# A change to a kernel

A Trainium2 kernel in raw Bass. Each change is traced through the code before it is run; then its result is given, and at the end why.

## The inputs

From the reference program:

~~~python
kernel_name = 'mk_adj_resnorm_d1_adj_r2_537992'
_drawn_inputs = setup_inputs
def setup_inputs(seed: int=0):
    np.random.seed(seed)
    _w = jnp.asarray
    def _rec_inputs():
        import jax
        import jax.numpy as jnp
        _gk = jax.random.key(seed)
        x = -0.0002422 + 1 * jax.random.normal(jax.random.fold_in(_gk, 1), (128, 128, 512), jnp.float32)
        _a = jax.random.bernoulli(jax.random.fold_in(_gk, 2), 0.125, (128, 128, 128))
        adj = _a.astype(jnp.int32)
        return (x, adj)
    x, adj = _rec_inputs()
    def _L0_gnn_setup():
        import jax, jax.numpy as jnp
        import numpy as np
        IN_DIM = 512
        OUT_DIM = 512
        BATCH = 128
        NUM_OBJS = 100
        key = jax.random.key(seed)
        k1, k2, k3, k4, k5 = jax.random.split(key, 5)
        stdv = 1.0 / np.sqrt(OUT_DIM)
        feature = jax.random.normal(k1, (BATCH, NUM_OBJS, IN_DIM), dtype=jnp.float32)
        graph = jax.random.randint(k2, (BATCH, NUM_OBJS, NUM_OBJS), 0, 2, dtype=jnp.int32)
        weight = jax.random.uniform(k3, (IN_DIM, OUT_DIM), dtype=jnp.float32, minval=-stdv, maxval=stdv)
        wq = jax.random.uniform(k4, (IN_DIM, OUT_DIM), dtype=jnp.float32, minval=-stdv, maxval=stdv)
        wk = jax.random.uniform(k5, (IN_DIM, OUT_DIM), dtype=jnp.float32, minval=-stdv, maxval=stdv)
        return {'feature': feature, 'graph': graph, 'weight': weight, 'wq': wq, 'wk': wk}
    _L0_gnn_all = _L0_gnn_setup()
    _L0_gnn_in = {k: v for k, v in _L0_gnn_all.items() if k in ('weight', 'wq', 'wk')}
    del _L0_gnn_all
    return {'x': x, 'adj': adj, 'L0_gnn_weight': _L0_gnn_in['weight'], 'L0_gnn_wq': _L0_gnn_in['wq'], 'L0_gnn_wk': _L0_gnn_in['wk']}
def setup_inputs(seed=0):
    import zlib
    import numpy as np
    out = dict(_drawn_inputs(seed))
    spreads = {}
    factors = {}
    for name, (base, spread) in spreads.items():
        noise = np.random.default_rng([zlib.crc32(name.encode()), seed]).standard_normal(out[name].shape)
        drawn = base * np.exp(spread * noise) if base else spread * noise
        out[name] = jnp.asarray(drawn.astype(out[name].dtype))
    for name, factor in factors.items():
        out[name] = (out[name] * factor).astype(out[name].dtype)
    return out
~~~

## The kernel

This version passes the check below. Parts that the changes do not touch are left out, as marked.

~~~python
from contextlib import ExitStack
import concourse.bass as bass
from concourse import mybir
F32 = mybir.dt.float32
F32R = mybir.dt.float32r
BF16 = mybir.dt.bfloat16
I32 = mybir.dt.int32
ALU = mybir.AluOpType
ACT = mybir.ActivationFunctionType
AX_X = mybir.AxisListType.X
P = 128
BANK = 512
HALF = 256
EPS = 1e-5
WARM_UP = 16
A11, A12, A22, S1, S2, S3, S4 = range(7)
# ... lines 17 to 19 left out
FIRST = 2
A21 = S4
WHOLE = 8
def graph_attention_layernorm(nc, xt, x, adjt, w, wqt, wkt, out):
    pairs = xt.shape[0]
    nodes, d = x.shape[1], x.shape[2]
    chunks = d // P
# ... lines 27 to 31 left out
    with ctx:
        def sb(name, shape, dt=F32, to=ctx):
            return to.enter_context(nc.sbuf_tensor(name, shape, dt))
        def sem(name):
            return ctx.enter_context(nc.semaphore(name))
        m_hi, m_lo = sb("m_hi", [P, 7, 2, HALF], F32R), sb("m_lo", [P, 7, 2, HALF], F32R)
        wy_hi, wy_lo = sb("wy_hi", [P, 4, 2, BANK], F32R), sb("wy_lo", [P, 4, 2, BANK], F32R)
        wr_hi, wr_lo = sb("wr_hi", [P, 3, 2, HALF], F32R), sb("wr_lo", [P, 3, 2, HALF], F32R)
# ... lines 40 to 52 left out
        with ExitStack() as setup:
            wq_hi, wq_lo = sb("wq_hi", [P, chunks, d], F32R, setup), sb("wq_lo", [P, chunks, d], F32R, setup)
            wk_hi, wk_lo = sb("wk_hi", [P, chunks, d], F32R, setup), sb("wk_lo", [P, chunks, d], F32R, setup)
            wqt_raw, wkt_raw = sb("wqt_raw", [P, chunks, d], F32, setup), sb("wkt_raw", [P, chunks, d], F32, setup)
            mt = sb("mt", [P, 4, 2, HALF], F32, setup)
            w_raw = sb("w_raw", [P, chunks, d], F32, setup)
            wt = sb("wt", [P, 4, 2, HALF], F32, setup)
        early_raw = [t[:, :, :].rearrange("p a (b c) -> p (a b) c", b=2) for t in (wqt_raw, wkt_raw)]
        xo_hi = [xo_hi0, sb("xo_hi1", [P, 7, 2, HALF], F32R)]
        xo_lo = [xo_lo0, sb("xo_lo1", [P, 7, 2, HALF], F32R)]
        v_hi = [sb(f"v_hi{s}", [P, 2 * d], F32R) for s in range(2)]
        v_lo = [sb(f"v_lo{s}", [P, 2 * d], F32R) for s in range(2)]
        x_in = [sb(f"x_in{s}", [P, 2, d]) for s in range(2)]
# ... lines 66 to 77 stand in the diff
        attended = bank[6:8]
        m_at = (0, 6)
        m_bank = [bank[m_at[i // 2] + i % 2] for i in range(chunks)]
        first_banks = (y_a, y_b), (v_c, y_c)
        def each_chunk(t, blocks):
            return t[:, blocks, :, :].rearrange("p k c n -> p c k n")
        def block_of(t, h, g):
            return t[:, 2 * h - 2:2 * h, (g - 1) * HALF:g * HALF]
# ... lines 86 to 91 left out
        def raw_of(r, k):
            if isinstance(r, int) and r * 4 + k in (2, 3):
                return early_raw[k % 2]
            return raw[k % 2]
        def each_pair(t):
            return t.rearrange("p (a b) -> p a b" if len(t.shape) == 2 else "p n (a b) -> p n a b", b=P)
# ... lines 98 to 104 stand in the diff
        stored = [sem(f"stored{s}") for s in range(4)]
        m_done, y_done, v_done, attn_done = sem("m_done"), sem("y_done"), sem("v_done"), sem("attn_done")
        half_set, zeros_set = sem("half_set"), sem("zeros_set")
        wqk_hi_done, wqk_split = sem("wqk_hi_done"), sem("wqk_split")
        m_copied, m_hi_done, m_split = sem("m_copied"), sem("m_hi_done"), sem("m_split")
        first_x_hi = [sem(f"first_x_hi{s}") for s in range(2)]
        first_x_lo = [sem(f"first_x_lo{s}") for s in range(2)]
        first_y_done, first_y_hi, first_y_lo = sem("first_y_done"), sem("first_y_hi"), sem("first_y_lo")
        first_v_done, first_v_hi, first_v_lo = sem("first_v_done"), sem("first_v_hi"), sem("first_v_lo")
        mt_done = sem("mt_done")
        wt_done, w_hi_done, wt_hi_done = sem("wt_done"), sem("w_hi_done"), sem("wt_hi_done")
        w_split, wt_split = sem("w_split"), sem("wt_split")
        x_hi_done = [sem(f"x_hi_done{s}") for s in range(2)]
        y_s1, y_c11_hi, y_c11_copied, y_hi_done = sem("y_s1"), sem("y_c11_hi"), sem("y_c11_copied"), sem("y_hi_done")
        v_s1, v_c11_hi, v_rest_hi, alpha_copied = sem("v_s1"), sem("v_c11_hi"), sem("v_rest_hi"), sem("alpha_copied")
        exp_done, p_hi_done, squared, normalised = sem("exp_done"), sem("p_hi_done"), sem("squared"), sem("normalised")
        x_lo_a = [sem(f"x_lo_a{s}") for s in range(2)]
        y_u2, y_u3, y_c22, y_c21, y_c12, y_c11_lo = (
            sem("y_u2"), sem("y_u3"), sem("y_c22"), sem("y_c21"), sem("y_c12"), sem("y_c11_lo"))
        v_u2, v_u3, v_c22, v_c21, v_c12, v_c11_lo, v_rest_lo = (
            sem("v_u2"), sem("v_u3"), sem("v_c22"), sem("v_c21"), sem("v_c12"), sem("v_c11_lo"), sem("v_rest_lo"))
        y_d_second, y_dc21_lo = sem("y_d_second"), sem("y_dc21_lo")
        alpha_added, masked_done, max_done, inv_done, p_lo_done = (
            sem("alpha_added"), sem("masked_done"), sem("max_done"), sem("inv_done"), sem("p_lo_done"))
        residual_done, mean_done, var_done = sem("residual_done"), sem("mean_done"), sem("var_done")
        x_sums = [sem(f"x_sums{s}") for s in range(2)]
        x_lo_s = [sem(f"x_lo_s{s}") for s in range(2)]
        y_d_first, y_lo_done = sem("y_d_first"), sem("y_lo_done")
        kept_done, rstd_done, offset_done = sem("kept_done"), sem("rstd_done"), sem("offset_done")
# ... lines 134 to 136 left out
        def there(r, k):
            return not isinstance(r, int) or 0 <= 4 * r + k < pairs
# ... lines 139 to 142 left out
        def _(sp):
            def load_raw(r, k):
                sp.dma_start(raw_of(r, k)[:, 0:4, :], xt[r * 4 + k, :, :, :]).then_inc(raw_loaded[k % 2], 16)
            def next_raw(r, k):
                sp.wait_ge(x_lo_a[k % 2], (r * 2 + k // 2 - 1) * 2)
                sp.wait_ge(x_lo_s[k % 2], (r * 2 + k // 2 - 1) * 2)
                load_raw(r, k)
            def half(r, k):
                q = r * 4 + k
                if there(r, k + 2):
                    if there(r, k):
                        sp.wait_ge(kept_done, q + 1)
                    sp.dma_start(adj_in[k % 2][:, :, :], adjt[q + 2, :, :, :]).then_inc(adj_loaded[k % 2], 16)
                if k % 2 == 0 and seven(r, k) and there(r, k + 5):
                    next_raw(r, k + 5)
                if there(r, k - 2):
                    sp.wait_ge(normalised, q - 1)
                    s = (k - 2) % 4
                    sp.dma_start(out_q[q - 2, :, :, :], x_in[s][:, :, :]).then_inc(stored[s], 16)
                if there(r, k + 1):
                    s = (k + 1) % 4
                    if there(r, k - 3):
                        sp.wait_ge(stored[s], (r + (k + 1) // 4) * 16)
                    elif q == 1:
                        sp.wait_ge(w_split, W_PARTS)
                        sp.wait_ge(wt_split, WT_PARTS)
                    sp.dma_start(x_in[s][:, :, :], x_q[q + 1, :, :, :]).then_inc(x_loaded[s], 16)
                if k % 2 == 0 and there(r, k) and there(r, k + 6):
                    next_raw(r, k + 6)
            for o in range(chunks):
# ... lines 173 to 191 stand in the diff
            half(-1, 3)
            for k in range(4):
                half(0, k)
            with sp.Fori(1, rounds - 2) as r:
                for k in range(4):
                    half(r, k)
            for k in range(4):
                half(rounds - 2, k)
            for k in range(4):
                half(rounds - 1, k)
            half(rounds, 0)
            for b in range(2):
                sp.wait_ge(normalised, pairs + b)
                sp.dma_start(out_q[pairs - 1, :, b, :], x_in[3][:, b, :]).then_inc(stored[3], 16)
            for s in range(4):
                sp.wait_ge(stored[s], rounds * 16 + (16 if s == 3 else 0))
        @block.tensor
        def _(pe):
            def product(to, left, right, opens):
                (l_hi, l_lo), (r_hi, r_lo) = left, right
                for c in range(2):
                    for n, (lt, rt) in enumerate([(l_hi, r_hi), (l_hi, r_lo), (l_lo, r_hi)]):
                        last = nc.tensor.matmul(to, lt[:, c, :], rt[:, c, :], start=opens and c == n == 0,
                                                stop=c == 1 and n == 2, skip_group_check=not opens)
                return last
            def y_product(k, j, s, to, opens=False):
                cols = slice(j * P, (j + 1) * P)
                return product(to[:, 0:HALF], (m_hi[:, k, :, cols], m_lo[:, k, :, cols]),
                               (xo_hi[s][:, k, :, :], xo_lo[s][:, k, :, :]), opens).then_inc(y_done, 1)
            def v_product(k, slot, s, to, opens=False):
                nodes_of = slice(slot * P, (slot + 1) * P)
                left = xo_hi[s][:, k, :, nodes_of], xo_lo[s][:, k, :, nodes_of]
                if k in (A11, A12, A22, S1):
                    cols = slice(slot * P, slot * P + HALF + P)
# ... lines 226 to 229 left out
            def whole_y(k, j, right, to, opens=False):
                cols = slice(j * P, (j + 1) * P)
# ... lines 232 to 235 left out
            def whole_v(k, beside, slot, to, alpha, opens=False):
                nodes_of = slice(slot * P, (slot + 1) * P)
                left = xo_hi[0][:, k, :, nodes_of], xo_lo[0][:, k, :, nodes_of]
                cols = slice(slot * P, slot * P + HALF + P) if alpha else slice(P, P + HALF)
                return product(to, left, (wy_hi[:, beside, :, cols], wy_lo[:, beside, :, cols]), opens
                               ).then_inc(first_v_done, 1)
            def first_step(j):
                one, other = first_banks[j]
                if j == 0:
                    for pp in range(2):
                        pe.wait_ge(first_x_lo[pp], 2)
                    pe.wait_ge(m_split, M_NTH[A11])
# ... lines 248 to 251 left out
                if j == 0:
                    for pp in range(2):
                        pe.wait_ge(first_x_lo[pp], 3)
                    pe.wait_ge(m_split, M_NTH[A12])
                whole_y(A12, j, 1, one)
                if j == 0:
                    pe.wait_ge(m_split, M_NTH[S4])
                whole_y(S4, j, 1, other)
            def first_half(k):
                u, j, slot = k + 2, k, k
                with_alpha = slice(0, HALF + P)
                left, right = slice(0, HALF), slice(HALF, BANK)
# ... lines 264 to 266 left out
                            pe.wait_ge(first_y_lo, free)
                        pe.wait_ge(m_split, M_NTH[product_of])
                    y_product(product_of, j, 1, to, opens)
                if k == 0:
                    pe.wait_ge(x_lo_a[1], 1)
                else:
# ... lines 273 to 279 stand in the diff
                whole_v(A21, S1, slot, v_c[:, with_alpha], True, opens=True)
                if k == 0:
                    pe.wait_ge(x_lo_s[1], 1)
                else:
                    pe.wait_ge(y_c21, 1)
                y(S2, y_b, 2, opens=True)
                if k == 0:
                    pe.wait_ge(mt_done, 4)
                else:
                    pe.wait_ge(first_v_lo, 3)
                whole_v(A11, S1, slot, v_b[:, left], False, opens=True)
                whole_v(A11, A11, slot, v_a[:, with_alpha], True, opens=True)
                if k == 1:
                    pe.wait_ge(y_c12, 1)
                y(S1, y_c, 4, opens=True)
# ... lines 295 to 300 stand in the diff
                pe.wait_ge(y_s1, k + 1)
                y(A12, y_a, 0)
                whole_v(A12, A22, slot, v_b[:, left], False)
                if k == 1:
                    attend(0, 0)
                pe.wait_ge(y_u3, k + 1)
                y(A22, y_b, 0)
                whole_v(A12, A12, slot, v_a[:, with_alpha], True)
                if k == 0:
                    pe.wait_ge(x_lo_s[1], 2)
# ... lines 311 to 313 left out
            def half(r, k):
                q = r * 4 + k
                u = q + 2
                n, m = q - FIRST, u - FIRST
# ... lines 318 to 321 left out
                has_v, has_y = there(r, k), there(r, k + 2)
                after_v = seven(r, k - 1)
                if has_v:
                    pe.wait_ge(y_c11_lo, n - slot + 2)
                    if slot == 1:
                        pe.wait_ge(y_lo_done, group * 3 + 2)
# ... lines 328 to 334 stand in the diff
                if has_y:
                    if j == 0:
                        pe.wait_ge(x_lo_a[1], next_group * 2 + 1)
                    pe.wait_ge(y_c11_lo, m)
                    y_product(A11, j, s_next, y_a, opens=True)
                if has_v:
                    if after_v:
# ... lines 342 to 347 stand in the diff
                    if j == 0:
                        pe.wait_ge(x_lo_s[1], next_group * 2 + 1)
                    pe.wait_ge(y_c21, m)
                    y_product(S2, j, s_next, y_b, opens=True)
                if has_v:
                    if after_v:
                        pe.wait_ge(v_c12, n)
                    else:
                        pe.wait_ge(wt_split, 2)
# ... lines 357 to 373 left out
                if has_y:
                    if j == 0:
                        pe.wait_ge(x_lo_a[1], next_group * 2 + 2)
# ... lines 377 to 380 left out
                if has_v:
                    if not after_v:
                        pe.wait_ge(wt_split, 3)
# ... lines 384 to 391 left out
                if has_y:
                    if j == 0:
                        pe.wait_ge(x_lo_s[1], next_group * 2 + 2)
                    pe.wait_ge(y_c22, m + 1)
                    y_product(S4, j, s_next, y_c)
            def attend(r, k):
# ... lines 398 to 400 left out
                if seven(r, k):
                    pe.wait_ge(v_c11_lo, q - FIRST + 1)
                    pe.wait_ge(v_rest_lo, q - FIRST + 1)
                else:
                    pe.wait_ge(first_v_lo, 3 * (q + 1))
                if there(r, k - 1):
                    pe.wait_ge(residual_done, q * 2)
                for b in range(2):
                    cols = slice(b * d, (b + 1) * d)
                    terms = [(p_hi, v_hi[s]), (p_hi, v_lo[s]), (p_lo, v_hi[s])]
                    for n, (p, v) in enumerate(terms):
                        last = nc.tensor.matmul(attended[b], p[:, b, :], v[:, cols], start=n == 0, stop=n == 2)
                    last.then_inc(attn_done, 1)
# ... lines 414 to 434 stand in the diff
            for k in range(2):
                first_half(k)
            for k in range(2, 4):
                half(0, k)
            with pe.Fori(1, rounds - 2) as r:
                for k in range(4):
                    half(r, k)
            for k in range(4):
                half(rounds - 2, k)
# ... lines 444 to 447 left out
        def _(act):
            def free_of(r, k, whole, nth):
                q = r * 4 + k
                if seven(r, k - 4):
                    act.wait_ge(v_done, (q - 4 - FIRST) * EACH + NTH[nth])
                elif there(r, k - 4) and whole:
                    act.wait_ge(first_v_done, (q - 4) * WHOLE + whole)
# ... lines 455 to 466 left out
            def x_hi_a2(r, k):
                s, pp = k // 2 % 2, k % 2
                free_of(r, k, WHOLE, A22)
                nc.scalar.copy(xo_hi[s][:, A12:S1, :, pp * P:(pp + 1) * P],
                               raw_of(r, k)[:, 2:4, :].rearrange("p k (c n) -> p k c n", c=2)).then_inc(x_hi_done[pp], 1)
# ... lines 472 to 531 left out
            def exponent(r, k):
# ... lines 533 to 536 left out
                for b in range(2):
                    last = nc.scalar.activation(expd[:, b, :], masked[:, b, :], ACT.Exp, bias=neg_max[:, b:b + 1],
                                                accum_out=row_sum[:, b:b + 1])
                last.then_inc(exp_done, 1)
            def p_high(r, k):
                q = r * 4 + k
                act.wait_ge(inv_done, q + 1)
                if there(r, k - 1):
                    act.wait_ge(attn_done, q * 2)
                for b in range(2):
                    last = nc.scalar.activation(p_hi[:, b, :], expd[:, b, :], ACT.Identity, scale=row_inv[:, b:b + 1])
                last.then_inc(p_hi_done, 1)
            def square(r, k):
# ... lines 550 to 555 left out
                for b in range(2):
                    last = nc.scalar.activation(squares[:, b, :], x_in[s][:, b, :], ACT.Square, bias=neg_mean[t][:, b:b + 1],
                                                accum_out=square_sum[t][:, b:b + 1])
                last.then_inc(squared, 1)
            def normalise(r, k):
                q, s, t = r * 4 + k, k % 4, k % 2
                act.wait_ge(offset_done, q + 1)
                for b in range(2):
                    last = nc.scalar.activation(x_in[s][:, b, :], x_in[s][:, b, :], ACT.Identity,
                                                bias=offset[t][:, b:b + 1], scale=rstd[t][:, b:b + 1])
                last.then_inc(normalised, 1)
            def half(r, k):
                j = k % 2
                if seven(r, k - 1) and there(r, k):
                    v_rest(r, k - 1)
                if there(r, k):
                    v_s1_copy(r, k)
                if j == 0 and there(r, k):
                    y_hi_c12(r, k + 1)
                if there(r, k + 2):
                    y_s1_copy(r, k + 2)
                if there(r, k + 4):
                    x_hi_a11(r, k + 4)
                if there(r, k - 1):
                    exponent(r, k - 1)
                    if not there(r, k):
                        v_rest(r, k - 1)
                if there(r, k):
                    copy_alpha(r, k)
                if there(r, k - 1):
                    p_high(r, k - 1)
                if j == 1 and there(r, k + 1):
                    y_hi_first_slot(r, k + 1)
                if there(r, k - 2):
                    square(r, k - 2)
                if there(r, k + 4):
                    x_hi_s123(r, k + 4)
                if there(r, k):
                    v_c11(r, k)
                if there(r, k + 2):
                    y_c11(r, k + 2)
                if there(r, k - 2):
                    normalise(r, k - 2)
                if there(r, k + 4):
                    x_hi_a2(r, k + 4)
                if j == 1 and there(r, k + 1):
                    y_hi_second_slot(r, k + 1)
                if j == 1 and there(r, k + 2):
                    y_hi_d_c21(r, k + 2)
                if there(r, k + 4):
                    x_hi_s4(r, k + 4)
# ... lines 607 to 617 left out
            def w_hi_pair(places, h):
                nc.scalar.copy(wy_hi[:, places, :, P:P + HALF],
                               w_raw[:, 2 * h - 2:2 * h, :].rearrange("p c (g b) -> p g c b", g=2)).then_inc(w_hi_done, 1)
# ... lines 621 to 625 left out
            def m_hi_sum(k, nth):
                act.wait_ge(mt_done, nth)
                nc.scalar.copy(m_hi[:, k, :, :], mt[:, k - A22, :, :]).then_inc(m_hi_done, 1)
            def first_y(j, n, places):
                act.wait_ge(first_y_done, 4 * j + 3 + n)
                nc.scalar.copy(both_slots(wy_hi[:, places, j, :]),
                               first_banks[j][n].rearrange("p (k a b) -> p k a b", k=2, b=P)).then_inc(first_y_hi, 1)
            def w_t_hi(k):
                nc.scalar.copy(wy_hi[:, k, :, P:P + HALF], wt[:, k - A22, :, :]).then_inc(wt_hi_done, 1)
            def first_v_c22(q):
                act.wait_ge(first_v_done, q * WHOLE + 5)
                nc.scalar.copy(v_hi[q][:, 3 * HALF:2 * d], v_cols(v_c, q)).then_inc(first_v_hi, 1)
            def first_v_c11(q):
                act.wait_ge(first_v_done, q * WHOLE + 7)
                nc.scalar.copy(v_hi[q][:, 0:HALF], v_cols(v_a, q)).then_inc(first_v_hi, 1)
            def first_v_c12_c21(q):
                act.wait_ge(first_v_done, q * WHOLE + 8)
                nc.scalar.copy(v_hi[q][:, HALF:3 * HALF], v_b).then_inc(first_v_hi, 1)
            c11_c21, c12_c22 = slice(A11, S1 + 1, S1 - A11), slice(A12, A22 + 1)
            for o in range(chunks):
                wqk_hi(o)
            for pp in range(2):
                act.wait_ge(raw_loaded[pp], 16)
                first_x(pp, slice(A11, A11 + 1), slice(1, 2))
# ... lines 650 to 688 stand in the diff
            y_s1_copy(0, 3)
# ... lines 690 to 697 stand in the diff
            y_c11(0, 3)
            act.wait_ge(first_v_done, WHOLE + 6)
            w_t_hi(A22)
            first_v_c11(1)
            y_hi_second_slot(0, 2)
            first_v_c12_c21(1)
            x_hi_a2(0, 5)
# ... lines 705 to 730 left out
        def _(dve):
            def low(lo, whole, hi):
                return nc.vector.tensor_tensor(lo, whole, hi.bitcast(F32), ALU.subtract)
            def add(to, one, other):
                return nc.vector.tensor_tensor(to, one, other, ALU.add)
            def x_lo_part(r, k, k0, k1, nth, done):
                s, pp = k // 2 % 2, k % 2
                n = slice(pp * P, (pp + 1) * P)
                dve.wait_ge(x_hi_done[pp], (r * 2 + k // 2 - 1) * 4 + nth)
                low(xo_lo[s][:, k0:k1, :, n], raw_of(r, k)[:, k0 + 1:k1 + 1, :].rearrange("p k (c n) -> p k c n", c=2),
                    xo_hi[s][:, k0:k1, :, n]).then_inc(done[pp], 1)
            def y_u2_add(r, k):
                m, j = r * 4 + k - FIRST, k % 2
                dve.wait_ge(y_s1, m + 1)
                dve.wait_ge(y_done, m * EACH + NTH[S2])
                add(yt[j][:, 1, :], y_b[:, 0:HALF], yt[j][:, 3, :]).then_inc(y_u2, 1)
            def y_u3_c22(r, k):
                m, j = r * 4 + k - FIRST, k % 2
                dve.wait_ge(y_done, m * EACH + NTH[S3])
                add(yt[j][:, 2, :], y_b[:, 0:HALF], yt[j][:, 3, :]).then_inc(y_u3, 1)
                dve.wait_ge(y_u3, m + 1)
                add(yt[j][:, 2, :], y_c[:, 0:HALF], yt[j][:, 2, :]).then_inc(y_c22, 1)
# ... lines 753 to 798 left out
            def keep(b, alpha, t):
                return nc.vector.scalar_tensor_tensor(out=masked[:, b, :], in0=alpha, scalar=0.0, in1=kept[t][:, b, :],
                                                      op0=ALU.max, op1=ALU.mult)
# ... lines 802 to 830 left out
            def p_low(r, k):
                q = r * 4 + k
                dve.wait_ge(p_hi_done, q + 1)
                for b in range(2):
                    last = nc.vector.scalar_tensor_tensor(out=p_lo[:, b, :], in0=expd[:, b, :], scalar=row_inv[:, b:b + 1],
                                                          in1=p_hi[:, b, :].bitcast(F32), op0=ALU.mult, op1=ALU.subtract)
                last.then_inc(p_lo_done, 1)
# ... lines 838 to 852 left out
            def half(r, k):
# ... lines 854 to 856 left out
                    y_c12_add(r, k + 1)
                if there(r, k):
                    v_u2_add(r, k)
                if there(r, k + 2):
                    y_u2_add(r, k + 2)
                if there(r, k - 1):
# ... lines 863 to 872 stand in the diff
                    variance(r, k - 2)
                if there(r, k + 2):
                    y_u3_c22(r, k + 2)
                if there(r, k):
                    mask_first(r, k)
# ... lines 878 to 899 left out
            def wqk_lo(o):
                for n, (lo, whole, hi) in enumerate([(wq_lo, wqt_raw, wq_hi), (wk_lo, wkt_raw, wk_hi)]):
                    dve.wait_ge(wqk_hi_done, 2 * o + n + 1)
                    low(lo[:, o, :], whole[:, o, :], hi[:, o, :]).then_inc(wqk_split, 1)
            def m_sum(k, one, other):
                nc.vector.tensor_tensor(mt[:, k, :, :], one, other, ALU.subtract).then_inc(mt_done, 1)
            def first_x(pp, places, blocks, nth):
                n = slice(pp * P, (pp + 1) * P)
                dve.wait_ge(first_x_hi[pp], nth)
                low(xo_lo[0][:, places, :, n], raw[pp][:, blocks, :].rearrange("p k (c n) -> p k c n", c=2),
                    xo_hi[0][:, places, :, n]).then_inc(first_x_lo[pp], 1)
            def w_lo_pair(places, h):
                dve.wait_ge(w_hi_done, h)
                low(wy_lo[:, places, :, P:P + HALF], w_raw[:, 2 * h - 2:2 * h, :].rearrange("p c (g b) -> p g c b", g=2),
                    wy_hi[:, places, :, P:P + HALF]).then_inc(w_split, 1)
            def m_lo_of(k, whole, nth):
                dve.wait_ge(m_hi_done, nth)
                low(m_lo[:, k, :, :], whole, m_hi[:, k, :, :]).then_inc(m_split, 1)
            def first_y(j, n, places):
                dve.wait_ge(first_y_hi, 2 * j + n + 1)
                low(both_slots(wy_lo[:, places, j, :]), first_banks[j][n].rearrange("p (k a b) -> p k a b", k=2, b=P),
                    both_slots(wy_hi[:, places, j, :])).then_inc(first_y_lo, 1)
# ... lines 922 to 927 stand in the diff
                low(v_lo[q][:, 3 * HALF:2 * d], v_cols(v_c, q), v_hi[q][:, 3 * HALF:2 * d]).then_inc(first_v_lo, 1)
            def first_v_c11(q):
                dve.wait_ge(first_v_hi, 3 * q + 2)
                keep(0, alpha_cols(v_a, q), q).then_inc(masked_done, 1)
                low(v_lo[q][:, 0:HALF], v_cols(v_a, q), v_hi[q][:, 0:HALF]).then_inc(first_v_lo, 1)
# ... lines 933 to 938 stand in the diff
                wqk_lo(o)
            for pp in range(2):
                first_x(pp, slice(A11, A11 + 1), slice(1, 2), 1)
# ... lines 942 to 949 stand in the diff
            m_sum(m_t1, mt[:, m_t3, :, :], m_block(1, 1))
            m_lo_of(A12, m_block(2, 1), 2)
# ... lines 952 to 993 stand in the diff
            residual(0, 0)
# ... lines 995 to 1000 stand in the diff
            for k in range(2, 4):
                half(0, k)
            with dve.Fori(1, rounds - 2) as r:
                for k in range(4):
                    half(r, k)
            for k in range(4):
                half(rounds - 2, k)
            for k in range(4):
                half(rounds - 1, k)
            half(rounds, 0)
# ... lines 1011 to 1015 left out
        def _(pool):
            def low(lo, whole, hi):
                return nc.gpsimd.tensor_tensor(lo, whole, hi.bitcast(F32), ALU.subtract)
            def s1_s3(r, k):
                pp, t = k % 2, raw_of(r, k)
                pool.wait_ge(raw_loaded[pp], (r * 2 + k // 2 + 1) * 16)
                nc.gpsimd.tensor_tensor(t[:, 4, :], t[:, 0, :], t[:, 3, :], ALU.add).then_inc(x_sums[pp], 1)
                nc.gpsimd.tensor_tensor(t[:, 6, :], t[:, 1, :], t[:, 0, :], ALU.subtract).then_inc(x_sums[pp], 1)
            def s2_s4(r, k):
                pp, t = k % 2, raw_of(r, k)
                pool.wait_ge(x_sums[pp], (r * 2 + k // 2 - 1) * 4 + 1)
                nc.gpsimd.tensor_tensor(t[:, 5, :], t[:, 4, :], t[:, 1, :], ALU.subtract).then_inc(x_sums[pp], 1)
                pool.wait_ge(x_sums[pp], (r * 2 + k // 2 - 1) * 4 + 3)
                nc.gpsimd.tensor_tensor(t[:, 7, :], t[:, 2, :], t[:, 5, :], ALU.subtract).then_inc(x_sums[pp], 1)
            def x_lo_part(r, k, k0, k1, nth):
                s, pp = k // 2 % 2, k % 2
                n = slice(pp * P, (pp + 1) * P)
                pool.wait_ge(x_hi_done[pp], (r * 2 + k // 2 - 1) * 4 + nth)
                low(xo_lo[s][:, k0:k1, :, n], raw[pp][:, k0 + 1:k1 + 1, :].rearrange("p k (c n) -> p k c n", c=2),
                    xo_hi[s][:, k0:k1, :, n]).then_inc(x_lo_s[pp], 1)
# ... lines 1036 to 1049 left out
            def edges_here(r, k):
                q, s = r * 4 + k, k % 2
                pool.wait_ge(adj_loaded[s], (r * 2 + k // 2 + 1) * 16)
                if there(r, k - 2):
                    pool.wait_ge(masked_done, q - 1)
            def keep(r, k):
                s = k % 2
                nc.gpsimd.tensor_scalar(kept[s][:, :, :], adj_in[s][:, :, :], 0.0, 0.0, ALU.is_equal, ALU.is_equal
                                        ).then_inc(kept_done, 1)
# ... lines 1059 to 1066 left out
            def half(r, k):
                j = k % 2
                if there(r, k):
                    edges_here(r, k)
                if j == 1 and there(r, k + 1):
                    y_diff(r, k + 1)
                if j == 0 and seven(r, k):
                    y_lo_c12(r, k + 1)
                if there(r, k):
                    keep(r, k)
                if j == 0 and there(r, k - 1) and there(r, k + 3):
                    x_lo_part(r, k + 3, S4, S4 + 1, 4)
                if j == 1 and there(r, k + 1):
                    y_lo_first_slot(r, k + 1)
                if there(r, k - 2):
                    root(r, k - 2)
                if there(r, k + 4):
                    x_lo_part(r, k + 4, S1, S4, 2)
                if there(r, k + 5):
                    s1_s3(r, k + 5)
                if j == 1 and there(r, k + 1):
                    y_lo_second_slot(r, k + 1)
                if there(r, k + 5):
                    s2_s4(r, k + 5)
                if j == 0 and there(r, k + 4):
                    x_lo_part(r, k + 4, S4, S4 + 1, 4)
            nc.gpsimd.memset(minus_half[:, :], -0.5).then_inc(half_set, 1)
            nc.gpsimd.memset(zeros[:, :], 0.0).then_inc(zeros_set, 1)
# ... lines 1095 to 1101 stand in the diff
                                    ).then_inc(wt_done, 1)
            pool.wait_ge(wt_done, 1)
            nc.gpsimd.tensor_tensor(wt[:, 2, :, :], block_of(w_raw, 2, 2), wt[:, 1, :, :], ALU.subtract
                                    ).then_inc(wt_done, 1)
# ... lines 1106 to 1124 stand in the diff
                    half(r, k)
            for k in range(4):
                half(rounds - 2, k)
            for k in range(4):
                half(rounds - 1, k)
            half(rounds, 0)
            for b in range(2):
                one = slice(b, b + 1)
# ... lines 1133 to 1138 left out
def kernel(x, adj, L0_gnn_weight, L0_gnn_wq, L0_gnn_wk):
# ... lines 1140 to 1143 left out
    batch, nodes, d = x.shape
    pairs, chunks = batch // 2, d // P
# ... lines 1146 to 1165 left out
~~~

## The check

Each version is built for the chip and then run in the instruction-level simulator with its race detector on. The run must end, and the outputs must be finite and agree with the reference within bounds. A version can fail by a data race, a semaphore race, a deadlock, NaN or inf, wrong values, a read of memory that it has not written, or a refusal by the build. The simulator fills memory that was never written with NaN and refuses most reads of bytes that still belong to an earlier tile.

## Change 1, to the kernel above

~~~diff
--- before.py
+++ after.py
@@ -66,12 +66,12 @@
         vt = [sb(f"vt{s}", [P, 3, HALF]) for s in range(2)]
         squares = sb("squares", [P, 2, d])
         x_in += [sb(f"x_in{s}", [P, 2, d]) for s in range(2, 4)]
+        p_hi, p_lo = sb("p_hi", [P, 2, nodes], F32R), sb("p_lo", [P, 2, nodes], F32R)
         adj_in = [sb(f"adj_in{s}", [P, 2, nodes], I32) for s in range(2)]
         kept = [sb(f"kept{s}", [P, 2, nodes]) for s in range(2)]
         alpha_part = sb("alpha_part", [P, nodes])
         masked = sb("masked", [P, 2, nodes])
         expd = sb("expd", [P, 2, nodes])
-        p_hi, p_lo = sb("p_hi", [P, 2, nodes], F32R), sb("p_lo", [P, 2, nodes], F32R)
         banks = ctx.enter_context(nc.psum_tensor("banks", [P, 8, BANK], F32))
         bank = [banks[:, i, :] for i in range(8)]
         v_a, v_b, v_c, y_a, y_b, y_c = bank[0:6]
@@ -98,7 +98,7 @@
         def both_slots(t):
             return each_pair(t)[:, ::3, :] if len(t.shape) == 2 else each_pair(t)[:, :, ::3, :]
         wqk_loaded = [sem(f"wqk_loaded{o}") for o in range(chunks)]
-        w_loaded = sem("w_loaded")
+        w_loaded = [sem(f"w_loaded{h}") for h in range(2)]
         raw_loaded = [sem(f"raw_loaded{s}") for s in range(2)]
         adj_loaded = [sem(f"adj_loaded{s}") for s in range(2)]
         x_loaded = [sem(f"x_loaded{s}") for s in range(4)]
@@ -173,19 +173,21 @@
                 sp.dma_start(wqt_raw[:, o, :], wqt[:, o, :]).then_inc(wqk_loaded[o], 16)
                 if o >= 2:
                     sp.dma_start(wkt_raw[:, o, :], wkt[:, o, :]).then_inc(wqk_loaded[o], 16)
+            def load_w(h):
+                sp.dma_start(w_raw[:, 2 * h:2 * h + 2, :], w[:, 2 * h:2 * h + 2, :]).then_inc(w_loaded[h], 16)
             for k in range(2):
                 load_raw(0, k)
-            sp.dma_start(w_raw[:, :, :], w).then_inc(w_loaded, 16)
+            load_w(0)
             sp.wait_ge(wqk_split, 2 * chunks)
             for k in range(2, 4):
                 sp.wait_ge(raw_loaded[k % 2], 16)
                 load_raw(0, k)
+            load_w(1)
+            half(-1, 2)
             for k in range(4, 6):
                 sp.wait_ge(first_x_lo[k % 2], 3)
                 sp.wait_ge(raw_loaded[k % 2], 32)
                 load_raw(0, k)
-            sp.wait_ge(wt_split, 1)
-            half(-1, 2)
             sp.wait_ge(m_split, M_PARTS)
             sp.wait_ge(x_lo_a[1], 2)
             sp.wait_ge(x_lo_s[1], 2)
@@ -273,7 +275,7 @@
                     pe.wait_ge(y_c11_lo, 1)
                 y(A11, y_a, 1, opens=True)
                 if k == 0:
-                    pe.wait_ge(w_split, 2)
+                    pe.wait_ge(w_split, 1)
                     pe.wait_ge(first_y_lo, 3)
                 else:
                     pe.wait_ge(first_v_lo, 1)
@@ -295,6 +297,8 @@
                 whole_v(A21, A11, slot, v_b[:, right], False)
                 pe.wait_ge(y_u2, k + 1)
                 y(S3, y_b, 0)
+                if k == 0:
+                    pe.wait_ge(w_split, 2)
                 whole_v(A22, A22, slot, v_c[:, with_alpha], True)
                 if k == 0:
                     pe.wait_ge(x_lo_a[1], 2)
@@ -328,7 +332,7 @@
                     if after_v:
                         pe.wait_ge(v_c11_lo, n)
                     else:
-                        pe.wait_ge(first_v_lo, 3 * FIRST)
+                        pe.wait_ge(first_v_lo, 3 * FIRST - 1)
                         pe.wait_ge(w_split, W_PARTS)
                         pe.wait_ge(m_split, M_PARTS)
                     v_product(A11, slot, s, v_a, opens=True)
@@ -342,6 +346,7 @@
                         pe.wait_ge(v_c21, n)
                         pe.wait_ge(alpha_added, n)
                     else:
+                        pe.wait_ge(first_v_lo, 3 * FIRST)
                         pe.wait_ge(wt_split, 1)
                     v_product(S2, slot, s, v_b, opens=True)
                 if has_y:
@@ -414,21 +419,26 @@
             pe.wait_ge(zeros_set, 1)
             for _ in range(WARM_UP):
                 nc.tensor.matmul(bank[2], zeros[:, 0:P], zeros[:, :], start=True, stop=True)
-            def m_products(o, i):
-                c = slice(i * P, (i + 1) * P)
-                for n, (a, b) in enumerate([(wq_hi, wk_hi), (wq_hi, wk_lo), (wq_lo, wk_hi)]):
-                    last = nc.tensor.matmul(m_bank[i], a[:, o, c], b[:, o, :], start=o == n == 0,
-                                            stop=o == chunks - 1 and n == 2)
-                return last
+            def m_product(a, b, o, i, first=False, last=False):
+                return nc.tensor.matmul(m_bank[i], a[:, o, i * P:(i + 1) * P], b[:, o, :], start=first, stop=last)
             for o in range(2):
+                pe.wait_ge(wqk_hi_done, 2 * (o + 1))
+                for i in range(chunks):
+                    m_product(wq_hi, wk_hi, o, i, first=o == 0)
                 pe.wait_ge(wqk_split, 2 * (o + 1))
                 for i in range(chunks):
-                    m_products(o, i)
+                    m_product(wq_lo, wk_hi, o, i)
+                    m_product(wq_hi, wk_lo, o, i)
             for i in range(chunks):
                 for o in range(2, chunks):
                     if i == 0:
+                        pe.wait_ge(wqk_hi_done, 2 * (o + 1))
+                    m_product(wq_hi, wk_hi, o, i)
+                for o in range(2, chunks):
+                    if i == 0:
                         pe.wait_ge(wqk_split, 2 * (o + 1))
-                    last = m_products(o, i)
+                    m_product(wq_lo, wk_hi, o, i)
+                    last = m_product(wq_hi, wk_lo, o, i, last=o == chunks - 1)
                 last.then_inc(m_done, 1)
             for j in range(2):
                 first_step(j)
@@ -650,39 +660,40 @@
                 first_x(pp, slice(A21, A21 + 1), slice(0, 1))
             for pp in range(2):
                 first_x(pp, slice(A12, A22 + 1), slice(2, 4))
-            act.wait_ge(w_loaded, 16)
-            w_hi_pair(slice(A11, S1 + 1, S1 - A11), 1)
-            w_hi_pair(slice(A12, A22 + 1), 2)
             act.wait_ge(m_done, 2)
             nc.scalar.copy(mt[:, S3 - A22, :, :], m_block(1, 2)).then_inc(m_copied, 1)
             m_hi_pair(slice(A11, S3 + 1, S3 - A11), 1)
             m_hi_pair(slice(A12, S4 + 1, S4 - A12), 2)
-            m_hi_sum(S1, 1)
+            act.wait_ge(w_loaded[0], 16)
+            w_hi_pair(slice(A11, S1 + 1, S1 - A11), 1)
             x_hi_a11(0, 2)
             x_hi_a11(0, 3)
+            m_hi_sum(S1, 1)
             m_hi_sum(S2, 2)
             first_y(0, 0, c11_c21)
             x_hi_s123(0, 2)
             first_y(0, 1, c12_c22)
             x_hi_s123(0, 3)
+            act.wait_ge(w_loaded[1], 16)
+            w_hi_pair(slice(A12, A22 + 1), 2)
             m_hi_sum(A22, 3)
-            x_hi_a2(0, 2)
             act.wait_ge(first_y_done, 6)
             m_hi_sum(S3, 4)
             first_y(1, 0, c11_c21)
+            x_hi_a2(0, 2)
+            first_y(1, 1, c12_c22)
             x_hi_a2(0, 3)
-            first_y(1, 1, c12_c22)
             y_s1_copy(0, 2)
             x_hi_s4(0, 2)
             x_hi_s4(0, 3)
-            act.wait_ge(wt_done, 4)
-            nc.scalar.copy(wr_hi[:, 0:2, :, :], wt[:, 2:4, :, :]).then_inc(wt_hi_done, 1)
             x_hi_a11(0, 4)
             x_hi_s123(0, 4)
             first_v_c22(0)
             y_c11(0, 2)
+            act.wait_ge(wt_done, 4)
+            nc.scalar.copy(wr_hi[:, 0:2, :, :], wt[:, 2:4, :, :]).then_inc(wt_hi_done, 1)
+            first_v_c11(0)
             nc.scalar.copy(wr_hi[:, S4 - S2, :, :], block_of(w_raw, 2, 2)).then_inc(w_hi_done, 1)
-            first_v_c11(0)
             first_v_c12_c21(0)
             x_hi_a2(0, 4)
             x_hi_s4(0, 4)
@@ -690,8 +701,8 @@
             exponent(0, 0)
             act.wait_ge(first_v_done, WHOLE + 2)
             w_t_hi(S1)
+            p_high(0, 0)
             x_hi_a11(0, 5)
-            p_high(0, 0)
             y_hi_first_slot(0, 2)
             x_hi_s123(0, 5)
             first_v_c22(1)
@@ -863,10 +874,10 @@
                     divide(r, k - 1)
                 if seven(r, k - 1):
                     v_rest_low(r, k - 1)
+                if there(r, k - 1):
+                    p_low(r, k - 1)
                 if there(r, k + 4):
                     x_lo_part(r, k + 4, A11, A12, 1, x_lo_a)
-                if there(r, k - 1):
-                    p_low(r, k - 1)
                 if there(r, k):
                     v_u3_c22(r, k)
                 if there(r, k - 2):
@@ -922,6 +933,8 @@
             def first_v_c22(q):
                 dve.wait_ge(first_v_hi, 3 * q + 1)
                 dve.wait_ge(kept_done, q + 1)
+                dve.wait_ge(x_lo_s[q], 2)
+                dve.wait_ge(x_lo_a[q], 2)
                 if q == 1:
                     dve.wait_ge(exp_done, 1)
                 keep(1, alpha_cols(v_c, q), q)
@@ -933,6 +946,11 @@
             def first_v_c12_c21(q):
                 dve.wait_ge(first_v_hi, 3 * q + 3)
                 low(v_lo[q][:, HALF:3 * HALF], v_b, v_hi[q][:, HALF:3 * HALF]).then_inc(first_v_lo, 1)
+            w_cols = slice(P, P + HALF)
+            def w_t_lo(lo, t0, t1, hi, nth):
+                dve.wait_ge(wt_hi_done, nth)
+                whole = wt[:, t0, :, :] if t1 == t0 + 1 else wt[:, t0:t1, :, :]
+                low(lo, whole, hi).then_inc(wt_split, 1)
             c11_c21, c12_c22 = slice(A11, S1 + 1, S1 - A11), slice(A12, A22 + 1)
             m_t4, m_t1, m_t2, m_t3 = range(4)
             for o in range(chunks):
@@ -942,8 +960,6 @@
                 first_x(pp, slice(A21, A21 + 1), slice(0, 1), 2)
             for pp in range(2):
                 first_x(pp, slice(A12, A22 + 1), slice(2, 4), 3)
-            w_lo_pair(slice(A11, S1 + 1, S1 - A11), 1)
-            w_lo_pair(slice(A12, A22 + 1), 2)
             m_lo_of(A11, m_block(1, 1), 1)
             m_lo_of(S3, m_block(1, 2), 1)
             dve.wait_ge(m_copied, 1)
@@ -952,42 +968,46 @@
             m_lo_of(S4, m_block(2, 2), 2)
             dve.wait_ge(mt_done, 1)
             m_sum(m_t2, m_block(2, 2), mt[:, m_t1, :, :])
-            m_lo_of(S1, mt[:, m_t1, :, :], 3)
+            w_lo_pair(slice(A11, S1 + 1, S1 - A11), 1)
             dve.wait_ge(mt_done, 2)
             m_sum(m_t4, m_block(2, 1), mt[:, m_t2, :, :])
             m_sum(m_t3, m_block(2, 2), mt[:, m_t3, :, :])
+            first_y(0, 0, c11_c21)
             m_lo_of(S2, mt[:, m_t2, :, :], 4)
-            first_y(0, 0, c11_c21)
+            first_y(0, 1, c12_c22)
             x_lo_part(0, 2, A11, A12, 1, x_lo_a)
             x_lo_part(0, 3, A11, A12, 1, x_lo_a)
-            first_y(0, 1, c12_c22)
             x_lo_part(0, 2, S1, S4, 2, x_lo_s)
             x_lo_part(0, 3, S1, S4, 2, x_lo_s)
             first_y(1, 0, c11_c21)
+            m_lo_of(S1, mt[:, m_t1, :, :], 3)
+            first_y(1, 1, c12_c22)
             m_lo_of(S3, mt[:, m_t3, :, :], 6)
-            first_y(1, 1, c12_c22)
+            y_u2_add(0, 2)
+            w_lo_pair(slice(A12, A22 + 1), 2)
             x_lo_part(0, 2, A12, S1, 3, x_lo_a)
             x_lo_part(0, 3, A12, S1, 3, x_lo_a)
-            y_u2_add(0, 2)
             m_lo_of(A22, mt[:, m_t4, :, :], 5)
+            y_u3_c22(0, 2)
             x_lo_part(0, 2, S4, S4 + 1, 4, x_lo_s)
             x_lo_part(0, 3, S4, S4 + 1, 4, x_lo_s)
-            y_u3_c22(0, 2)
             first_v_c22(0)
             y_c11_low(0, 2)
             x_lo_part(0, 4, A11, A12, 1, x_lo_a)
             y_c21_add(0, 2)
             first_v_c11(0)
-            dve.wait_ge(w_hi_done, 3)
-            low(wr_lo[:, S4 - S2, :, :], block_of(w_raw, 2, 2), wr_hi[:, S4 - S2, :, :]).then_inc(w_split, 1)
+            w_t_lo(wr_lo[:, 0:2, :, :], 2, 4, wr_hi[:, 0:2, :, :], 1)
             first_v_c12_c21(0)
             row_max(0, 0)
             y_c12_add(0, 2)
-            x_lo_part(0, 4, A12, S1, 3, x_lo_a)
+            dve.wait_ge(w_hi_done, 3)
+            low(wr_lo[:, S4 - S2, :, :], block_of(w_raw, 2, 2), wr_hi[:, S4 - S2, :, :]).then_inc(w_split, 1)
             y_u2_add(0, 3)
             divide(0, 0)
+            x_lo_part(0, 4, A12, S1, 3, x_lo_a)
+            p_low(0, 0)
+            w_t_lo(wy_lo[:, S1, :, w_cols], 1, 2, wy_hi[:, S1, :, w_cols], 2)
             x_lo_part(0, 5, A11, A12, 1, x_lo_a)
-            p_low(0, 0)
             y_u3_c22(0, 3)
             first_v_c22(1)
             y_c11_low(0, 3)
@@ -995,6 +1015,7 @@
             y_c21_add(0, 3)
             y_diff(0, 3)
             first_v_c11(1)
+            w_t_lo(wy_lo[:, A22, :, w_cols], 0, 1, wy_hi[:, A22, :, w_cols], 3)
             first_v_c12_c21(1)
             y_lo_d_c21(0, 3)
             x_lo_part(0, 5, A12, S1, 3, x_lo_a)
@@ -1095,7 +1116,14 @@
             for k in range(2, 4):
                 s1_s3(0, k)
                 s2_s4(0, k)
-            pool.wait_ge(w_loaded, 16)
+            s1_s3(0, 4)
+            s2_s4(0, 4)
+            edges_here(0, 0)
+            keep(0, 0)
+            pool.wait_ge(half_set, 1)
+            pool.wait_ge(first_y_done, WHOLE)
+            for h in range(2):
+                pool.wait_ge(w_loaded[h], 16)
             nc.gpsimd.tensor_tensor(wt[:, 1, :, :], block_of(w_raw, 1, 2), block_of(w_raw, 1, 1), ALU.subtract
                                     ).then_inc(wt_done, 1)
             nc.gpsimd.tensor_tensor(wt[:, 3, :, :], block_of(w_raw, 2, 2), block_of(w_raw, 1, 2), ALU.subtract
@@ -1106,19 +1134,13 @@
             pool.wait_ge(wt_done, 3)
             nc.gpsimd.tensor_tensor(wt[:, 0, :, :], block_of(w_raw, 2, 1), wt[:, 2, :, :], ALU.subtract
                                     ).then_inc(wt_done, 1)
-            s1_s3(0, 4)
-            s2_s4(0, 4)
-            pool.wait_ge(half_set, 1)
-            pool.wait_ge(wt_hi_done, 1)
-            low(wr_lo[:, 0:2, :, :], wt[:, 2:4, :, :], wr_hi[:, 0:2, :, :]).then_inc(wt_split, 1)
-            half(0, 0)
-            cols = slice(P, P + HALF)
-            for k, nth in ((S1, 2), (A22, 3)):
-                if k == A22:
-                    half(0, 1)
-                pool.wait_ge(wt_hi_done, nth)
-                low(wy_lo[:, k, :, cols], wt[:, k - A22, :, :], wy_hi[:, k, :, cols]).then_inc(wt_split, 1)
-            for k in range(2, 4):
+            s1_s3(0, 5)
+            s2_s4(0, 5)
+            for pp in range(2):
+                pool.wait_ge(x_lo_s[pp], 2)
+            x_lo_part(0, 4, S1, S4, 2)
+            x_lo_part(0, 4, S4, S4 + 1, 4)
+            for k in range(1, 4):
                 half(0, k)
             with pool.Fori(1, rounds - 2) as r:
                 for k in range(4):
~~~

### Trace

1. Hunks in order:
- Allocation: `p_hi, p_lo` move ahead of `adj_in`.
- `w_loaded` becomes two semaphores.
- SP: W loads in halves; `half(-1, 2)` runs earlier; the `wt_split` wait goes.
- PE `first_half`: `w_split` 2 splits into 1 then 2.
- PE `half`: `first_v_lo` 5, then 6.
- PE M products: reordered on `wqk_hi_done` and `wqk_split`, banks 0, 1, 6, 7.
- ACT prologue: reordered.
- DVE `half`: `p_low` precedes `x_lo_part`.
- DVE prologue: reordered, takes three `wt` lows, `first_v_c22` gains two waits.
- Pool: prologue takes `half(0, 0)` inline, loses the `wt` lows.

2. Allocation. Setup bytes per partition: wq/wk hi/lo 0..32768, `wqt_raw` ..40960, `wkt_raw` ..49152, `mt` ..57344, `w_raw` ..65536, `wt` ..73728. Over them: `xo_hi1`, `xo_lo1` ..28672, `v_hi` ..36864, `v_lo` ..45056, `x_in0/1` ..53248, `vt` ..59392, `squares` ..63488, `x_in2/3` ..71680. The next 2048 bytes, 71680..73728, are `wt[:, 3]`. `adj_in` used to stand there; now `p_hi` and `p_lo` do, and `adj_in` begins at 73728, clear of setup. The total is unchanged.

3. Can the early adjacency load hit setup data? `half(-1, 2)` has q = -2: it issues only the load of pair 0 into `adj_in[0]`, with no wait. That buffer is now free of setup, so dropping `wt_split` there is sound. `half(-1, 3)` still follows the `m_split`, `x_lo_a[1]` and `x_lo_s[1]` waits, and fills `x_in[0]` over `wkt_raw`, the raw x of pair 3, after its lows. `x_in[2]` keeps the `q == 1` waits on `W_PARTS` and `WT_PARTS`.

4. Can `p_hi` overwrite `wt[:, 3]` while it is read? Readers are ACT's copy of `wt[:, 2:4]` and DVE's `w_t_lo(wr_lo..., 2, 4, ..., 1)`. `p_high(0, 0)` waits `inv_done` 1, made by `divide(0, 0)`, later on DVE than that `w_t_lo`. The Trainium skill calls VectorE a strict FIFO. `p_low` follows `p_hi_done`. Pool's writes of `wt` precede `wt_done` 4, which ACT awaited. Closed.

5. Halves of W. `w_hi_pair(..., 1)` reads chunks 0:2 after `w_loaded[0]`; pair 2 and `block_of(w_raw, 2, 2)` come after `w_loaded[1]`. Pool waits both. DVE lows wait `w_hi_done` 1, 2, 3, in ACT's order. Every reader is covered.

6. PE with `w_split` 1. The products before the new wait are (A21,S1), (A11,S1), (A11,A11), (A21,A11): their W blocks are A11 and S1, exactly pair 1. (A22,A22), (A12,A22), (A12,A12) come after `w_split` 2.

7. `half(0, 2)` with `first_v_lo` 5. DVE increments for q = 1 are c22 = 4, c11 = 5, c12_c21 = 6. `v_a` is last read by `first_v_c11(1)`, keep and low, before count 5; `v_b` is read by c12_c21, and the S2 product into `v_b` now waits 6. Right banks, right counts.

8. M products. `m_product(wq_hi, wk_hi)` waits both hi copies of chunk o; the lo terms wait `wqk_split` 2(o+1). Each bank opens once, with `first=o == 0`, and closes on its last wq_hi*wk_lo term. The groups are in four different banks, so no start clears another's `has_written` bits. All 12 terms per bank remain.

9. The `m_split` order changes from S1, S2, S3, A22 to S2, S1, S3, A22 at counts 5 to 8. The table `M_NTH` is in lines left out and is not altered. If S1 has 5 and S2 has 6, a wait for 5 alone would not cover S1. PE issues y(S2) before y(S1), however, and S2's wait of 6 covers both lows. S3 and A22 keep 7 and 8. The `m_hi_done` counts 3, 4, 5, 6 keep ACT's order S1, S2, A22, S3.

10. Does ACT's earlier `x_hi_a11(0, 2)` write `xo_hi1` over `wq_hi` too soon? It comes after `m_hi_pair(..., 2)`, which reads banks 6 and 7 and so needs all four `m_done`; its body is left out, but its place relative to the write is unchanged.

11. DVE prologue for a cycle. `y_u2_add(0, 2)` waits y_s1 and y(S2). These need `m_split` 6 and `first_y_lo` 3, both earlier on DVE, and ACT's `y_s1_copy`, which follows `x_hi_a2` and `first_y`. PE's y(S3) needs y_u2 and `m_split` 7, earlier too. PE then waits `w_split` 2, produced right after `y_u2_add`; ACT's pair 2 hi copy precedes `y_s1_copy`. PE's `x_lo_a[1]` 2 comes next. `y_u3_c22` needs only y(S3) and y(S1). No cycle.

12. The added waits in `first_v_c22(q)`: `x_lo_s[q]` 2 and `x_lo_a[q]` 2 are met by the lows of pairs 2 and 3, all earlier. They protect `v_lo[0]` and `v_lo[1]`, which lie over `wqt_raw` and `wkt_raw`.

13. `w_t_lo` for S1 waits `wt_hi_done` 2; ACT's `w_t_hi(S1)` follows first_v_done 10, the second product of pair 1, the last to read S1's W. It precedes `p_high(0, 0)`, so `p_low`, earlier on DVE, is not starved as long as PE reaches 10 without `p_low`. PE reaches 10 with `first_v_lo` 3 and y_c21 1, both before `divide`. The A22 low waits 3, after product 14, (A12,A22). `wt_split` is now all DVE, in order 1, 2, 3. Shapes are [P,2,256] and [P,2,2,256] on both sides, SBUF operands of one start partition.

14. Pool. The inlined `half(0, 0)` has edges, keep, sums of pair 5, and the lows of pair 4; its other branches are false at k = 0. `s1_s3(0, 4)` waits raw_loaded[0] 48. Could its increments of `x_lo_s` mix with DVE's? The new waits for 2 on both `x_lo_s` put DVE's increments first. `kept_done` 1, `first_y_done` 8 and `wt_done` 4 depend on nothing later in Pool. The low of S4 for pair 4 needs x_hi_done[0] 8, given by ACT without `kept_done` 2.

15. Steady loop. DVE's `p_low(k-1)` now precedes the A11 low of pair k+4, which PE first needs in a later half. `p_high(k-1)` needs `inv_done`, already made, and PE's current or earlier half. No cycle in first, middle or last rounds; the last ones skip by `there`.

16. SP's `half(0, 0)` waits x_lo_a[0] 4, now after `divide(0, 0)`. The adjacency of pair 1 and `x_in[0]`, `x_in[1]` are issued before that wait, so nothing DVE needs first is held.

17. The riskiest new access is `p_hi` over `wt[:, 3]`, closed by `act.wait_ge(inv_done, q + 1)` behind DVE's `w_t_lo`. Next is the swapped `m_split` order, closed by PE's S2-before-S1 order. No fault was found; what remains is the left-out bodies. The forecast is a pass.

Verdict before the run: it passes the check (chance of passing: 85 in 100).

### Result

The version passed the check. It also gave the right result on a Trainium2 chip.

## Why change 1 passed

A near version failed with a semaphore race:

~~~text
SemaphoreRace: DVE (I-3278) waits for semaphore $186 x_lo_s0 >= 2, which can be met by Pool (I-4323) (incremented it to 2) and also by DVE (I-3272) (incremented it to 3): on hardware the wait may pass after either.
~~~

From that version to this one:

~~~diff
--- before.py
+++ after.py
@@ -1135,7 +1135,9 @@
             nc.gpsimd.tensor_tensor(wt[:, 0, :, :], block_of(w_raw, 2, 1), wt[:, 2, :, :], ALU.subtract
                                     ).then_inc(wt_done, 1)
-            x_lo_part(0, 4, S1, S4, 2)
             s1_s3(0, 5)
             s2_s4(0, 5)
+            for pp in range(2):
+                pool.wait_ge(x_lo_s[pp], 2)
+            x_lo_part(0, 4, S1, S4, 2)
             x_lo_part(0, 4, S4, S4 + 1, 4)
             for k in range(1, 4):
~~~

The weak place is `x_lo_s[0]`, which DVE and Pool both increment. DVE gives it two counts for pair 2: `x_lo_part(0, 2, S1, S4, 2, x_lo_s)` and `x_lo_part(0, 2, S4, S4 + 1, 4, x_lo_s)`. Pool gives counts 3 and 4 for pair 4. The change adds `dve.wait_ge(x_lo_s[q], 2)` in `first_v_c22`, and at q = 0 it means pair 2's two lows.

Pool's pair 4 low waits only for `x_hi_done[0]` 6, from ACT. No printed wait ahead of it in the near version requires DVE's second pair 2 low. Pool could therefore supply count 2 and DVE count 3, which is what the message reports for `x_lo_s0 >= 2`: Pool "incremented it to 2", DVE "to 3".

Here `for pp in range(2): pool.wait_ge(x_lo_s[pp], 2)` stands before both pair 4 lows. Only DVE can have brought `x_lo_s[0]` to 2 by then, so Pool's counts are always 3 and 4. The same loop puts DVE's two counts of `x_lo_s[1]` before Pool's pair 5 lows in `half(0, 1)` and `half(0, 2)`.

The deciding rule, that different increments must not be able to meet one wait, comes from the message. This version passed the simulator and gave the right result on the chip; the near version on a chip is not run.

The trace in hindsight. The forecast was right. Step 14 decided it: "The new waits for 2 on both `x_lo_s` put DVE's increments first", the line missing from the near version. Step 12 found the new DVE waits but did not ask who else increments them; step 14 supplied that. Step 17 ranked `p_hi` over `wt[:, 3]` as riskiest and left this semaphore out.

Steps 9 and 10 rested on left-out lines: the `M_NTH` table and the body of `m_hi_pair`. The simulator pass settles both doubts for the check, along with the possible cycles of steps 11, 15 and 16. The overlay bytes of step 2 recount to 71680 and 73728.

To carry over. When a change adds a wait on a semaphore that two engines increment, or moves one engine's increment earlier, list every increment by engine and count, and find what orders each increment that the wait does not count after that wait or after the increments that it counts.
